# Re-spacing of the embedding gathers and shuffles on GpSimd: a separate schedule for the first tile

A Trainium2 kernel in raw Bass, reviewed for correctness before it was run.

## The reference

~~~python
import numpy as np
import jax
import jax.numpy as jnp
def _softmax(x, axis=-1):
    return jax.nn.softmax(x, axis=axis)
def _gelu(x):
    return jax.nn.gelu(x, approximate=True)
def _silu(x):
    return jax.nn.silu(x)
def _sigmoid(x):
    return jax.nn.sigmoid(x)
def _layernorm(x, axis=-1, eps=1e-05):
    m = jnp.mean(x, axis=axis, keepdims=True)
    v = jnp.var(x, axis=axis, keepdims=True)
    return (x - m) / jnp.sqrt(v + eps)
def _scatter_add(tgt, idx, src, axis=0):
    return tgt.at[idx].add(src)
def _segment_sum(src, seg, n):
    return jax.ops.segment_sum(src, seg, n)
kernel_name = 'mk_rec_standalone_d1_rec_r8_1d18ba'
def setup_inputs(seed: int=0):
    np.random.seed(seed)
    _w = jnp.asarray
    def _rec_inputs():
        import jax
        import jax.numpy as jnp
        _rk = jax.random.key(seed)
        r_X = jax.random.randint(jax.random.fold_in(_rk, 1), (2048, 39), 0, 1000, jnp.int32)
        return r_X
    r_X = _rec_inputs()
    def _L0_rec_setup():
        import jax, jax.numpy as jnp
        import numpy as np
        NUM_FIELDS = 39
        VOCAB_PER_FIELD = 1000
        EMB = 64
        HEADS = 2
        LAYERS = 3
        BATCH = 2048
        FLAT = NUM_FIELDS * EMB
        def _mhsa(x, Wq, Wk, Wv, Wr):
            B, n, D = x.shape
            dh = D // HEADS
            q = (x @ Wq).reshape(B, n, HEADS, dh)
            k = (x @ Wk).reshape(B, n, HEADS, dh)
            v = (x @ Wv).reshape(B, n, HEADS, dh)
            scores = jnp.einsum('bihd,bjhd->bhij', q, k)
            attn = jax.nn.softmax(scores, axis=-1)
            out = jnp.einsum('bhij,bjhd->bihd', attn, v).reshape(B, n, D)
            out = out + x @ Wr
            return jax.nn.relu(out)
        key = jax.random.key(seed)
        ks = jax.random.split(key, 12)
        X = jax.random.randint(ks[0], (BATCH, NUM_FIELDS), 0, VOCAB_PER_FIELD, dtype=jnp.int64 if jax.config.jax_enable_x64 else jnp.int32)
        emb_table = jax.random.normal(ks[1], (NUM_FIELDS * VOCAB_PER_FIELD, EMB), jnp.float32) * 0.05
        WQ = jax.random.normal(ks[2], (LAYERS, EMB, EMB), jnp.float32) * 0.05
        WK = jax.random.normal(ks[3], (LAYERS, EMB, EMB), jnp.float32) * 0.05
        WV = jax.random.normal(ks[4], (LAYERS, EMB, EMB), jnp.float32) * 0.05
        WR = jax.random.normal(ks[5], (LAYERS, EMB, EMB), jnp.float32) * 0.05
        W1 = jax.random.normal(ks[6], (FLAT, 512), jnp.float32) * 0.02
        b1 = jnp.zeros((512,), jnp.float32)
        W2 = jax.random.normal(ks[7], (512, 256), jnp.float32) * 0.02
        b2 = jnp.zeros((256,), jnp.float32)
        W3 = jax.random.normal(ks[8], (256, 1), jnp.float32) * 0.02
        b3 = jnp.zeros((1,), jnp.float32)
        Wlin = jax.random.normal(ks[9], (FLAT, 1), jnp.float32) * 0.02
        return {'X': X, 'emb_table': emb_table, 'WQ': WQ, 'WK': WK, 'WV': WV, 'WR': WR, 'W1': W1, 'b1': b1, 'W2': W2, 'b2': b2, 'W3': W3, 'b3': b3, 'Wlin': Wlin}
    _L0_rec_all = _L0_rec_setup()
    _L0_rec_in = {k: v for k, v in _L0_rec_all.items() if k in ('emb_table', 'WQ', 'WK', 'WV', 'WR', 'W1', 'b1', 'W2', 'b2', 'W3', 'b3', 'Wlin')}
    del _L0_rec_all
    return {'r_X': r_X, 'L0_rec_emb_table': _L0_rec_in['emb_table'], 'L0_rec_WQ': _L0_rec_in['WQ'], 'L0_rec_WK': _L0_rec_in['WK'], 'L0_rec_WV': _L0_rec_in['WV'], 'L0_rec_WR': _L0_rec_in['WR'], 'L0_rec_W1': _L0_rec_in['W1'], 'L0_rec_b1': _L0_rec_in['b1'], 'L0_rec_W2': _L0_rec_in['W2'], 'L0_rec_b2': _L0_rec_in['b2'], 'L0_rec_W3': _L0_rec_in['W3'], 'L0_rec_b3': _L0_rec_in['b3'], 'L0_rec_Wlin': _L0_rec_in['Wlin']}
def reference(r_X, L0_rec_emb_table, L0_rec_WQ, L0_rec_WK, L0_rec_WV, L0_rec_WR, L0_rec_W1, L0_rec_b1, L0_rec_W2, L0_rec_b2, L0_rec_W3, L0_rec_b3, L0_rec_Wlin):
    import jax
    import jax.numpy as jnp
    def _L0_rec_ref(X, emb_table, WQ, WK, WV, WR, W1, b1, W2, b2, W3, b3, Wlin):
        import jax, jax.numpy as jnp
        import numpy as np
        NUM_FIELDS = 39
        VOCAB_PER_FIELD = 1000
        EMB = 64
        HEADS = 2
        LAYERS = 3
        BATCH = 2048
        FLAT = NUM_FIELDS * EMB
        def _mhsa(x, Wq, Wk, Wv, Wr):
            B, n, D = x.shape
            dh = D // HEADS
            q = (x @ Wq).reshape(B, n, HEADS, dh)
            k = (x @ Wk).reshape(B, n, HEADS, dh)
            v = (x @ Wv).reshape(B, n, HEADS, dh)
            scores = jnp.einsum('bihd,bjhd->bhij', q, k)
            attn = jax.nn.softmax(scores, axis=-1)
            out = jnp.einsum('bhij,bjhd->bihd', attn, v).reshape(B, n, D)
            out = out + x @ Wr
            return jax.nn.relu(out)
        offsets = jnp.arange(NUM_FIELDS, dtype=X.dtype) * VOCAB_PER_FIELD
        embed_x = emb_table[X + offsets[None, :]]
        att = embed_x
        for i in range(LAYERS):
            att = _mhsa(att, WQ[i], WK[i], WV[i], WR[i])
        B = att.shape[0]
        att_output = jax.nn.relu(att.reshape(B, FLAT) @ Wlin)
        h = embed_x.reshape(B, FLAT)
        h = jax.nn.relu(h @ W1 + b1)
        h = jax.nn.relu(h @ W2 + b2)
        dnn_output = jax.nn.relu(h @ W3 + b3)
        return jax.nn.sigmoid(att_output + dnn_output)
    y = _L0_rec_ref(r_X, L0_rec_emb_table, L0_rec_WQ, L0_rec_WK, L0_rec_WV, L0_rec_WR, L0_rec_W1, L0_rec_b1, L0_rec_W2, L0_rec_b2, L0_rec_W3, L0_rec_b3, L0_rec_Wlin)
    return y
_drawn_inputs = setup_inputs
def setup_inputs(seed=0):
    import zlib
    import numpy as np
    out = dict(_drawn_inputs(seed))
    spreads = {'L0_rec_b1': (0.0, 0.8), 'L0_rec_b2': (0.0, 0.8)}
    factors = {'L0_rec_emb_table': 8.0,
     'L0_rec_WQ': 8.0,
     'L0_rec_WK': 8.0,
     'L0_rec_WV': 8.0,
     'L0_rec_WR': 8.0,
     'L0_rec_W1': 8.0,
     'L0_rec_W2': 8.0,
     'L0_rec_W3': 8.0,
     'L0_rec_Wlin': 8.0}
    for name, (base, spread) in spreads.items():
        noise = np.random.default_rng([zlib.crc32(name.encode()), seed]).standard_normal(out[name].shape)
        drawn = base * np.exp(spread * noise) if base else spread * noise
        out[name] = jnp.asarray(drawn.astype(out[name].dtype))
    for name, factor in factors.items():
        out[name] = (out[name] * factor).astype(out[name].dtype)
    return out
~~~

## The kernel before

This version passed the check below.

~~~python
import itertools
from contextlib import ExitStack
import concourse.bass as bass
from concourse import mybir
F32 = mybir.dt.float32
F32R = mybir.dt.float32r
I32 = mybir.dt.int32
ALU = mybir.AluOpType
ACTF = mybir.ActivationFunctionType
AX = mybir.AxisListType
def autoint(nc, X, table, WQ, WK, WV, WR, W1, b1, W2, b2, W3, b3, Wlin, out):
    BATCH, F = X.shape
    VOCAB = table.shape[0] // F
    D = table.shape[1]
    L = WQ.shape[0]
    H = 2
    DH = D // H
    N1, N2 = W1.shape[1], W2.shape[1]
    TB = 128
    TILES = BATCH // TB
    NP = TB // 2
    UP = 8
    C = UP * F
    UL = NP // UP
    NU = L * UL
    TOTAL = TILES * NU
    XC = NP * F
    FC = (F + 1) // 2
    LASTW = (F - 2 * (FC - 1)) * D
    BK = 4
    NB = FC // BK
    ER = 10
    HF = H * F
    FOLDS = (F - 1).bit_length()
    KR = 64 + F
    W = 512
    KC = N1 // 128
    EAT = W - TB
    G = UP
    SR = 256
    YR = HF + D
    VS = 3
    PS = 2
    XS = 5
    EXP_AT, PV_AT, NEW_AT = 1, 2, 3
    LEAD = 2
    STEPS = TOTAL + NEW_AT + 1
    H1T_AT = FC - 1
    L2_PARTS = [range(0, KC // 2)] + [range(c, c + 1) for c in range(KC // 2, KC)]
    L2_AT = H1T_AT + 1
    CONVERT_AHEAD = 2
    CR = 3
    WS = 4
    L2_LAST = L2_AT + len(L2_PARTS) - 1
    SUM_AT = 0
    W3_AT = 2
    NEXT = 17
    FIELDS_AT = [2, 2, 2, 2, 2, 2, 2, 2, 1, 2, 0, 2, 0, 2, 2, 0, 2, 2, 2, 0, 2, 2, 2, 2]
    FIRST_FIELDS_AT = [10] + 9 * [2] + [1, 2, 1, 2, 2, 1, 2]
    SHUFFLE_AT = {8: 0, 10: 1, 12: 2, 15: 3, 19: 4}
    LAG = NU - NEXT
    GATHERED = list(itertools.accumulate(FIELDS_AT[NEXT:] + FIELDS_AT[:NEXT]))
    FIRST_GATHERED = list(itertools.accumulate(FIRST_FIELDS_AT))
    def chunk_steps(gathered, first, start):
        steps = []
        for n in range(FC):
            ready = first + next(i for i, done in enumerate(gathered) if done >= min(2 * n + 2, F)) + 1
            steps.append(max(ready, steps[-1] + 1 if steps else start))
        return steps
    CHUNK_STEPS = chunk_steps(GATHERED, -LAG, -3)
    FIRST_CHUNK_STEPS = chunk_steps(FIRST_GATHERED, 0, 0)
    def chunk_at(s):
        if s in FIRST_CHUNK_STEPS:
            return 1, FIRST_CHUNK_STEPS.index(s)
        for t in (s // NU + 1, s // NU + 2):
            at = s - (t - 1) * NU
            if 1 < t < TILES and at in CHUNK_STEPS:
                return t, CHUNK_STEPS.index(at)
        return None
    def fields_at(s):
        if s < len(FIRST_GATHERED):
            return 1, range(FIRST_GATHERED[s] - FIRST_FIELDS_AT[s], FIRST_GATHERED[s])
        t, i = (s + LAG) // NU + 1, (s + LAG) % NU
        n = FIELDS_AT[s % NU]
        return (t, range(GATHERED[i] - n, GATHERED[i])) if 1 < t < TILES else (t, range(0))
    ctx = ExitStack()
    with ctx:
        def sb(name, shape, dt=F32):
            return ctx.enter_context(nc.sbuf_tensor(name, shape, dt))
        def bank(name):
            return ctx.enter_context(nc.psum_tensor(name, [128, W], F32))
        def sem(name):
            return ctx.enter_context(nc.semaphore(name))
        ident = sb("ident", [128, 128])
        ones_c = sb("ones_c", [128, 1])
        w_hi = sb("w_hi", [128, L, 3 * 128], F32R)
        w_lo = sb("w_lo", [128, L, 3 * 128], F32R)
        w1_hi = sb("w1_hi", [128, FC, N1], F32R)
        w1_lo = sb("w1_lo", [128, FC, N1], F32R)
        w2 = sb("w2", [128, KC, N2])
        b1_b = sb("b1_b", [128, N1])
        b2_b = sb("b2_b", [128, N2])
        w3_b = sb("w3_b", [128, N2])
        b3_b = sb("b3_b", [128, 1])
        wl_in = sb("wl_in", [F, 2, D])
        wl = sb("wl", [128, F])
        idx_in = sb("idx_in", [128, TILES, F], I32)
        f_off = sb("f_off", [128, F], I32)
        idx_t = sb("idx_t", [128, 2, F], I32)
        emb = sb("emb", [128, ER, 2 * D])
        embT = sb("embT", [128, 2, FC, TB])
        c_hi = sb("c_hi", [128, CR, TB], F32R)
        c_lo = sb("c_lo", [128, CR, TB], F32R)
        xs = sb("xs", [128, 2, XC])
        w1_in = xs[:, 1, 0:WS * N1].rearrange("q (s n) -> q s n", n=N1)
        x_hi = sb("x_hi", [128, XS, C], F32R)
        x_lo = sb("x_lo", [128, XS, C], F32R)
        w_all = embT[:, 1].rearrange("q c b -> q (c b)")[:, 0:L * (3 * 128 + D)].rearrange("q (l c) -> q l c", l=L)
        yv = sb("yv", [128, L, UP, YR])
        v_sb = sb("v_sb", [KR, VS, H, G, DH])
        v_x = sb("v_x", [KR, VS, G, DH])
        mx = sb("mx", [KR, G, H])
        sd = sb("sd", [KR, G, H, F])
        pe_sb = sd
        den = sb("den", [KR, G, H])
        rd = sb("rd", [KR, G, H])
        pn = sb("pn", [KR, PS, G, H, 64])
        pt = sb("pt", [KR, G, 2, F])
        red = sb("red", [128, TILES * NP])
        w_in = red[0:D, 0:2 * L * D].rearrange("q (k d) -> q k d", d=D)
        wT = red[0:D, 2 * L * D:4 * L * D].rearrange("q (k d) -> q k d", d=D)
        h1 = sb("h1", [128, N1])
        h1T = sb("h1T", [128, KC, 128])
        h2 = sb("h2", [128, N2])
        h2w = sb("h2w", [128, N2])
        dnn = sb("dnn", [128, TILES])
        att_o = sb("att_o", [128, TILES])
        dnn_o = sb("dnn_o", [128, TILES])
        tot = sb("tot", [128, TILES])
        y_out = sb("y_out", [TILES, 128])
        X0, X1, Ob, Mb = (bank(n) for n in ("X0", "X1", "Ob", "Mb"))
        XB = [X0, X1]
        SV = ctx.enter_context(nc.psum_tensor("SV", [128, 4 * W], F32))
        sv_regions = SV[0:KR, :].rearrange("q (g w) -> q g w", w=SR)
        sv_scores = sv_regions[:, :, 0:HF].rearrange("q g (h f) -> q g h f", f=F)
        sv_values = sv_regions[:, :, HF:HF + D].rearrange("q g (h c) -> q h g c", c=DH)
        ld_w = sem("ld_w")
        ld_i = sem("ld_i")
        ld_d = sem("ld_d")
        pre_pool = sem("pre_pool")
        pre_dve = sem("pre_dve")
        pre_pe = sem("pre_pe")
        weights_ready = sem("weights_ready")
        ld_w1 = [sem(f"ld_w1_{k}") for k in range(WS)]
        w1_hi_ready = sem("w1_hi_ready")
        w1_lo_ready = sem("w1_lo_ready")
        c_hi_ready = sem("c_hi_ready")
        c_lo_ready = sem("c_lo_ready")
        idx_ready = sem("idx_ready")
        idx_copied = sem("idx_copied")
        gathered = [sem(f"gathered{k}") for k in range(2 * ER)]
        first_tr_ps = sem("first_tr_ps")
        first_embT = sem("first_embT")
        tr_ps = sem("tr_ps")
        embT_ready = sem("embT_ready")
        shuffled = sem("shuffled")
        l1_ps = sem("l1_ps")
        h1_ready = sem("h1_ready")
        h1T_ps = sem("h1T_ps")
        h1T_ready = sem("h1T_ready")
        l2_ps = sem("l2_ps")
        h2_ready = sem("h2_ready")
        h2w_ready = sem("h2w_ready")
        lin_mult = sem("lin_mult")
        lin_sum = sem("lin_sum")
        dchain = sem("dchain")
        xh_ready = sem("xh_ready")
        xl_ready = sem("xl_ready")
        y_ps = sem("y_ps")
        y_ready = sem("y_ready")
        sv_ps = sem("sv_ps")
        v_ready = sem("v_ready")
        v_moved = [sem(f"v_moved{k}") for k in range(VS)]
        mx_ready = sem("mx_ready")
        sd_ready = sem("sd_ready")
        e_ready = sem("e_ready")
        den_ready = sem("den_ready")
        rd_ready = sem("rd_ready")
        pn_ready = sem("pn_ready")
        t_ps = sem("t_ps")
        pt_ready = sem("pt_ready")
        o_ps = sem("o_ps")
        x_new = sem("x_new")
        fin_pe = sem("fin_pe")
        fin_dve = sem("fin_dve")
        fin_act = sem("fin_act")
        stored = sem("stored")
        LD_W = 16 * (2 + 2 * L + 2 * L + 2)
        LD_D = 16 * 5
        block = ctx.enter_context(nc.Block())
        def regions(j):
            return slice(j * (G // 2), (j + 1) * (G // 2))
        def landed(eng, t, f):
            at = f % (2 * ER)
            eng.wait_ge(gathered[at], 16 * (t * len(range(at, F, 2 * ER)) + f // (2 * ER) + 1))
        def chunk_count(t, n):
            return (t - 1) * FC + n + 1
        def layer_of(u):
            return (u % NU) // UL
        def tile_step(s):
            return s // NU, s % NU
        def outputs(u):
            return u // NU * (NU - UL) + min(u % NU + 1, NU - UL)
        def last_outputs(u):
            return u // NU * UL + max(u % NU + 1 - (NU - UL), 0)
        def x_buffer(l):
            return min(l, 1)
        def weighted_outputs(u):
            return xs[:, 1, layer_cols(u)].rearrange("q (p f) -> q p f", f=F)
        def converted_at(s):
            t, n = tile_step(s + CONVERT_AHEAD + 1)
            return (t, n) if n < FC and t < TILES else None
        def chunk_embedded(eng, t, n):
            if t > 0:
                eng.wait_ge(embT_ready, chunk_count(t, n))
            else:
                eng.wait_ge(first_embT, n // BK + 1)
        def layer_cols(u):
            return slice((u % UL) * C, (u % UL + 1) * C)
        def x_pair(u, e, p):
            at = (u % UL) * C + p * F
            return xs[64 * e:64 * e + D, x_buffer(layer_of(u)), at:at + F]
        def at_least(eng, semaphore, value):
            if value > 0:
                eng.wait_ge(semaphore, value)
        @block.sync
        def _(sp):
            sp.dma_start(idx_in[:], X.rearrange("(t p) f -> p t f", p=TB)).then_inc(ld_i, 16)
            sp.dma_start(w_in[:, 0:L, :], WQ.rearrange("l d c -> d l c")).then_inc(ld_w, 16)
            sp.dma_start(w_in[:, L:2 * L, :], WK.rearrange("l d c -> d l c")).then_inc(ld_w, 16)
            sp.wait_ge(pre_pool, 1)
            for l in range(L):
                for e in range(2):
                    lo = 64 * e
                    sp.dma_start(w_all[lo:lo + D, l, 256 + lo:256 + lo + D], WR[l]).then_inc(ld_w, 16)
                    sp.dma_start(w_all[lo:lo + D, l, 384:384 + D], WV[l]).then_inc(ld_w, 16)
            for e in range(2):
                sp.dma_start(wl_in[:, e, :], Wlin.rearrange("(f d) o -> f (d o)", f=F)).then_inc(ld_w, 16)
            sp.dma_start(w2[:], W2.rearrange("(c p) n -> p c n", p=128)).then_inc(ld_d, 16)
            sp.dma_start(b1_b[:], b1[None, :].to_broadcast([128, N1])).then_inc(ld_d, 16)
            sp.dma_start(b2_b[:], b2[None, :].to_broadcast([128, N2])).then_inc(ld_d, 16)
            sp.dma_start(w3_b[:], W3.rearrange("n o -> o n").to_broadcast([128, N2])).then_inc(ld_d, 16)
            sp.dma_start(b3_b[:], b3[None, :].to_broadcast([128, 1])).then_inc(ld_d, 16)
            for n in range(FC):
                w = LASTW if n == FC - 1 else 128
                at_least(sp, w1_lo_ready, n - WS + 1)
                sp.dma_start(w1_in[0:w, n % WS, :], W1[n * 128:n * 128 + w, :]).then_inc(ld_w1[n % WS], 16)
            for u in range(TOTAL):
                sp.wait_ge(v_ready, 2 * (u + 1))
                for b in range(2):
                    lo, hi = 64 * b, 64 * (1 - b)
                    sp.dma_start(v_x[hi:hi + F, u % VS, :, :], v_sb[lo:lo + F, u % VS, 1 - b, :, :]).then_inc(v_moved[u % VS], 16)
            sp.wait_ge(fin_act, 1)
            sp.dma_start(out.rearrange("(t p) o -> t (p o)", p=128), y_out[:]).then_inc(stored, 16)
            sp.wait_ge(stored, 16)
        def shuffle(eng, t, k, e, odd):
            n = BK - 1 if odd and k == NB - 1 else BK
            src = embT[64 * odd:64 * odd + D, t % 2, k * BK:k * BK + n, NP * e:NP * (e + 1)]
            dst = xs[64 * e:64 * e + D, 0, :].rearrange("q (p f) -> q f p", f=F)
            f0 = 2 * BK * k + odd
            return eng.tensor_copy(dst[:, f0:f0 + 2 * (n - 1) + 1:2, :], src)
        @block.gpsimd
        def _(pool):
            nc.gpsimd.memset(w_all, 0.0).then_inc(pre_pool, 1)
            nc.gpsimd.iota(f_off[:], pattern=[[VOCAB, F]], base=0, channel_multiplier=0).then_inc(pre_pool, 1)
            nc.gpsimd.memset(ident[:], 0.0).then_inc(pre_pool, 1)
            pool.wait_ge(pre_pool, 3)
            nc.gpsimd.affine_select(out=ident[:], in_=ident[:], compare_op=ALU.not_equal, fill=1.0, base=0,
                                    pattern=[[-1, 128]], channel_multiplier=1).then_inc(pre_pool, 1)
            nc.gpsimd.memset(pn[:], 0.0).then_inc(pre_pool, 1)
            def gather(t, f):
                n = f // 2
                if f == 0:
                    nc.gpsimd.tensor_copy(idx_t[:, t % 2, :], idx_in[:, t, :]).then_inc(idx_copied, 1)
                    pool.wait_ge(idx_copied, t + 1)
                before = t * FC + n - ER
                if f % 2 == 0 and 0 <= before < FC:
                    pool.wait_ge(first_tr_ps, before // BK + 1)
                elif f % 2 == 0 and before >= FC:
                    pool.wait_ge(tr_ps, before - FC + 1)
                nc.gpsimd.indirect_dma_start(
                    out=emb[:, n % ER, f % 2 * D:(f % 2 + 1) * D], out_offset=None, in_=table,
                    in_offset=bass.IndirectOffsetOnAxis(ap=idx_t[:, t % 2, f:f + 1], axis=0),
                ).then_inc(gathered[f % (2 * ER)], 16)
            def shuffle_for(t, k):
                pool.wait_ge(embT_ready, (t - 1) * FC + BK * (k + 1))
                pool.wait_ge(sv_ps, 2 * ((t - 1) * NU + UL))
                pool.wait_ge(xl_ready, (t - 1) * NU + UL)
                for e in range(2):
                    for odd in range(2):
                        pool.wait_ge(shuffled, t * NB * 4 + k * 4 + e * 2 + odd)
                        shuffle(nc.gpsimd, t, k, e, odd).then_inc(shuffled, 1)
                pool.wait_ge(shuffled, t * NB * 4 + k * 4 + 4)
            pool.wait_ge(idx_ready, 1)
            for f in range(F):
                gather(0, f)
            pool.wait_ge(first_tr_ps, NB)
            for s in range(TOTAL):
                t, ts = tile_step(s)
                at_least(pool, o_ps, s - PV_AT)
                for f in fields_at(s)[1]:
                    gather(fields_at(s)[0], f)
                shuffles = ts in SHUFFLE_AT and t + 1 < TILES
                if shuffles:
                    for back in range(min(4, s + 1)):
                        for f in fields_at(s - back)[1]:
                            landed(pool, fields_at(s - back)[0], f)
                    shuffle_for(t + 1, SHUFFLE_AT[ts])
        @block.tensor
        def _(pe):
            pe.wait_ge(pre_pool, 5)
            pe.wait_ge(ld_w, LD_W)
            for k in range(2 * L):
                nc.tensor.transpose(X0[0:D, k * D:(k + 1) * D], w_in[:, k, :], ident[0:D, 0:D])
            nc.tensor.transpose(X1[0:128, 0:F], wl_in[:].rearrange("f e d -> f (e d)"),
                                ident[0:F, 0:F]).then_inc(pre_pe, 1)
            pe.wait_ge(pre_dve, 1)
            for l in range(L):
                for h in range(H):
                    for e in range(2):
                        last = nc.tensor.matmul([Ob, Mb][h][64 * e:64 * e + D, l * D:(l + 1) * D],
                                                wT[DH * h:DH * (h + 1), L + l, :],
                                                wT[DH * h:DH * (h + 1), l, :], start=True, stop=True)
            last.then_inc(pre_pe, 1)
            pe.wait_ge(weights_ready, 1)
            pe.wait_ge(ld_d, LD_D)
            def first_embedding(k):
                at_least(pe, first_embT, k)
                for c in range(BK):
                    n = k * BK + c
                    w = LASTW if n == FC - 1 else 128
                    for f in range(2 * n, min(2 * n + 2, F)):
                        landed(pe, 0, f)
                    last = nc.tensor.transpose(Mb[0:w, c * 128:(c + 1) * 128], emb[:, n % ER, 0:w], ident[:])
                last.then_inc(first_tr_ps, 1)
            def embedding(t, n, alone):
                w = LASTW if n == FC - 1 else 128
                for f in range(2 * n, min(2 * n + 2, F)):
                    landed(pe, t, f)
                at_least(pe, embT_ready, chunk_count(t, n) - 1)
                nc.tensor.matmul(Ob[0:w, EAT:EAT + TB], emb[:, n % ER, 0:w], ident[:], start=alone, stop=True,
                                 is_transpose=True, skip_group_check=True).then_inc(tr_ps, 1)
            def first_layer(t, n):
                i = t * FC + n
                pe.wait_ge(c_lo_ready, i + 1)
                if n == 0:
                    at_least(pe, h2_ready, t)
                nc.tensor.matmul(Mb[:], c_lo[:, i % CR, :], w1_hi[:, n, :], start=(n == 0), stop=False)
                nc.tensor.matmul(Mb[:], c_hi[:, i % CR, :], w1_lo[:, n, :], start=False, stop=False)
                return nc.tensor.matmul(Mb[:], c_hi[:, i % CR, :], w1_hi[:, n, :], start=False, stop=(n == FC - 1))
            def dense(t, s):
                if s < FC - 1:
                    last = first_layer(t, s + 1)
                    if s == FC - 2:
                        last.then_inc(l1_ps, 1)
                elif s == H1T_AT:
                    pe.wait_ge(h1_ready, t + 1)
                    for c in range(KC):
                        last = nc.tensor.transpose(Mb[:, c * 128:(c + 1) * 128], h1[:, c * 128:(c + 1) * 128], ident[:])
                    last.then_inc(h1T_ps, 1)
                elif s <= L2_LAST:
                    pe.wait_ge(h1T_ready, t + 1)
                    for c in L2_PARTS[s - L2_AT]:
                        last = nc.tensor.matmul(Mb[:, 0:N2], h1T[:, c, :], w2[:, c, :], start=(c == 0), stop=(c == KC - 1))
                    if s == L2_LAST:
                        last.then_inc(l2_ps, 1)
                elif t + 1 < TILES:
                    first_layer(t + 1, 0)
            def product(out_ps, l, at, slot):
                nc.tensor.matmul(out_ps, w_hi[:, l, at:at + 128], x_lo[:, slot, :], start=True, stop=False)
                nc.tensor.matmul(out_ps, w_lo[:, l, at:at + 128], x_hi[:, slot, :], start=False, stop=False)
                return nc.tensor.matmul(out_ps, w_hi[:, l, at:at + 128], x_hi[:, slot, :], start=False, stop=True)
            def transposes(u, j):
                for g in range(G // 2):
                    last = nc.tensor.transpose(XB[j][0:KR, g * 128:g * 128 + KR],
                                               pn[:, u % PS, j * (G // 2) + g, :, :].rearrange("q h f -> q (h f)")[:, 0:KR],
                                               ident[0:KR, 0:KR])
                last.then_inc(t_ps, 1)
            def scores(u):
                l = layer_of(u)
                for j in range(2):
                    at_least(pe, v_ready, 2 * (u - 1) + j + 1)
                    for pp in range(2):
                        for e, b in ((0, 0), (1, 1), (0, 1), (1, 0)):
                            p = 4 * j + 2 * pp + b
                            at = ((2 * j + e) * 2 + pp) * SR
                            last = nc.tensor.matmul(SV[64 * b:64 * b + F, at:at + YR], x_pair(u, e, p),
                                                    yv[64 * e:64 * e + D, l, p, :],
                                                    start=True, stop=True, skip_group_check=True)
                    last.then_inc(sv_ps, 1)
            def attended(u):
                pe.wait_ge(v_moved[u % VS], 32 * (u // VS + 1))
                for p in range(UP):
                    j, pp, b = p // 4, p % 4 // 2, p % 2
                    if p % 4 == 0:
                        pe.wait_ge(pt_ready, 2 * u + j + 1)
                    for e in range(2):
                        g = (2 * j + e) * 2 + pp
                        for h in range(H):
                            lo, po = 64 * h, 64 * e + DH * h
                            v = v_sb[lo:lo + F, u % VS, h, g, :] if b == h else v_x[lo:lo + F, u % VS, g, :]
                            last = nc.tensor.matmul(Ob[po:po + DH, p * F:(p + 1) * F], v, pt[lo:lo + F, g, b, :],
                                                    start=False, stop=True, skip_group_check=True)
                last.then_inc(o_ps, 1)
            for k in range(NB):
                first_embedding(k)
            pe.wait_ge(first_embT, NB)
            pe.wait_ge(w1_lo_ready, FC)
            first_layer(0, 0)
            for s in range(STEPS):
                t, ts = tile_step(s)
                u = s - PV_AT
                if s < TOTAL:
                    pe.wait_ge(xl_ready, s + 1)
                    for h in range(H):
                        at_least(pe, pt_ready, 2 * (u - 1) + h + 1)
                        product(XB[h][:, 0:C], layer_of(s), h * 128, s % XS).then_inc(y_ps, 1)
                    dense(t, ts)
                if 0 < u <= TOTAL:
                    if layer_of(u - 1) == L - 1:
                        pe.wait_ge(lin_mult, last_outputs(u - 1))
                    else:
                        pe.wait_ge(x_new, outputs(u - 1))
                if 0 <= u < TOTAL:
                    if chunk_at(s - 1):
                        pe.wait_ge(embT_ready, chunk_count(*chunk_at(s - 1)))
                    product(Ob[:, 0:C], layer_of(u), 256, u % XS)
                if chunk_at(s):
                    embedding(*chunk_at(s), u < 0)
                if 0 <= u < TOTAL:
                    pe.wait_ge(pn_ready, u + 1)
                    for j in range(2):
                        pe.wait_ge(y_ready, min(2 * s + j + 1, 2 * TOTAL))
                        transposes(u, j)
                if s < TOTAL:
                    pe.wait_ge(y_ready, 2 * s + 2)
                    scores(s)
                if 0 <= u < TOTAL:
                    attended(u)
            pe.wait_ge(lin_sum, TILES * UL)
            for t in range(TILES):
                for e in range(2):
                    lo = 64 * e
                    last = nc.tensor.matmul(X0[lo:lo + NP, t:t + 1], red[lo:lo + D, t * NP:(t + 1) * NP],
                                            ones_c[lo:lo + D, :], start=True, stop=True)
            last.then_inc(fin_pe, 1)
            pe.wait_ge(fin_dve, 2)
            nc.tensor.transpose(X1[0:TILES, 0:128], tot[:], ident[:]).then_inc(fin_pe, 1)
        @block.scalar
        def _(act):
            def first_embedding(k):
                act.wait_ge(first_tr_ps, k + 1)
                n = BK - 1 if k == NB - 1 else BK
                last = nc.scalar.copy(embT[:, 0, k * BK:k * BK + n, :].rearrange("q c b -> q (c b)"), Mb[:, 0:n * 128])
                if n < BK:
                    last = nc.scalar.copy(embT[0:LASTW, 0, k * BK + n, :], Mb[0:LASTW, n * 128:])
                last.then_inc(first_embT, 1)
            def evacuate_embedding(t, n):
                w = LASTW if n == FC - 1 else 128
                act.wait_ge(tr_ps, chunk_count(t, n))
                nc.scalar.copy(embT[0:w, t % 2, n, :], Ob[0:w, EAT:EAT + TB]).then_inc(embT_ready, 1)
            def split_high(u):
                if u % NU < UL:
                    act.wait_ge(shuffled, (u // NU + 1) * NB * 4)
                else:
                    act.wait_ge(x_new, outputs(u - UL))
                at_least(act, o_ps, u - XS + 1)
                nc.scalar.copy(x_hi[:, u % XS, :], xs[:, x_buffer(layer_of(u)), layer_cols(u)]).then_inc(xh_ready, 1)
            def convert_high(t, n):
                i = t * FC + n
                w = LASTW if n == FC - 1 else 128
                chunk_embedded(act, t, n)
                if i >= CR:
                    at_least(act, o_ps, (i - CR) // FC * NU + (i - CR) % FC - PV_AT)
                    act.wait_ge(c_lo_ready, i - CR + 1)
                nc.scalar.copy(c_hi[0:w, i % CR, :], embT[0:w, t % 2, n, :]).then_inc(c_hi_ready, 1)
            act.wait_ge(weights_ready, 1)
            for k in range(NB):
                for n in range(k * BK, (k + 1) * BK):
                    w = LASTW if n == FC - 1 else 128
                    act.wait_ge(ld_w1[n % WS], 16 * (n // WS + 1))
                    nc.scalar.copy(w1_hi[0:w, n, :], w1_in[0:w, n % WS, :]).then_inc(w1_hi_ready, 1)
                first_embedding(k)
                if k == 0:
                    for n in range(CONVERT_AHEAD + 1):
                        convert_high(0, n)
            for u in range(LEAD):
                split_high(u)
            for s in range(STEPS):
                t, ts = tile_step(s)
                u = s - NEW_AT
                if 0 <= u < TOTAL and layer_of(u) < L - 1:
                    act.wait_ge(o_ps, u + 1)
                    if layer_of(u) == 0:
                        at_least(act, lin_sum, (u // NU - 1) * UL + u % UL + 1)
                    nc.scalar.activation(xs[:, 1, layer_cols(u)], Ob[:, 0:C], ACTF.Relu).then_inc(x_new, 1)
                if chunk_at(s - 1):
                    at_least(act, o_ps, s - PV_AT)
                    evacuate_embedding(*chunk_at(s - 1))
                if s + LEAD < TOTAL:
                    split_high(s + LEAD)
                if s < TOTAL:
                    at_least(act, sv_ps, 2 * s)
                    for h in range(H):
                        act.wait_ge(y_ps, 2 * s + h + 1)
                        nc.scalar.copy(yv[:, layer_of(s), :, h * F:(h + 1) * F],
                                       XB[h][:, 0:C].rearrange("q (p f) -> q p f", f=F)).then_inc(y_ready, 1)
                u = s - EXP_AT
                if 0 <= u < TOTAL:
                    at_least(act, pn_ready, u)
                    act.wait_ge(sd_ready, 2 * u + 2)
                    nc.scalar.activation(pe_sb[:], sd[:], ACTF.Exp).then_inc(e_ready, 1)
                    at_least(act, o_ps, u - VS + 1)
                    for j in range(2):
                        nc.scalar.copy(v_sb[:, u % VS, :, regions(j), :], sv_values[:, :, regions(j), :]).then_inc(v_ready, 1)
                if s < TOTAL and ts == H1T_AT:
                    act.wait_ge(h1T_ps, t + 1)
                    nc.scalar.activation(h1T[:].rearrange("q k b -> q (k b)"), Mb[:], ACTF.Relu).then_inc(h1T_ready, 1)
                u = s - PV_AT
                if 0 <= u < TOTAL:
                    at_least(act, o_ps, u)
                    for j in range(2):
                        act.wait_ge(t_ps, 2 * u + j + 1)
                        nc.scalar.copy(pt[:, j * (G // 2):(j + 1) * (G // 2), :, :].rearrange("q g b f -> q (g b) f"),
                                       XB[j][0:KR, :].rearrange("q (n f) -> q n f", f=64)[:, :, 0:F]).then_inc(pt_ready, 1)
                if converted_at(s):
                    convert_high(*converted_at(s))
            act.wait_ge(fin_pe, 2)
            nc.scalar.activation(y_out[:], X1[0:TILES, 0:128], ACTF.Sigmoid).then_inc(fin_act, 1)
        @block.vector
        def _(dve):
            nc.vector.memset(SV[:], 0.0)
            nc.vector.memset(ones_c[:], 1.0)
            nc.vector.memset(w1_hi[LASTW:, FC - 1, :].bitcast(F32), 0.0)
            nc.vector.memset(w1_lo[LASTW:, FC - 1, :].bitcast(F32), 0.0)
            dve.wait_ge(ld_i, 16)
            dve.wait_ge(pre_pool, 2)
            nc.vector.tensor_tensor(idx_in[:], idx_in[:],
                                    f_off[:, None, :].to_broadcast([128, TILES, F]), ALU.add).then_inc(idx_ready, 1)
            dve.wait_ge(pre_pe, 1)
            nc.vector.tensor_copy(wl[:], X1[:, 0:F])
            nc.vector.tensor_copy(red[0:D, 2 * L * D:4 * L * D], X0[0:D, 0:2 * L * D]).then_inc(pre_dve, 1)
            for l in range(L):
                nc.vector.tensor_copy(yv[:, l, :, HF:YR], w_all[:, l:l + 1, 384:384 + D].to_broadcast([128, UP, D]))
            dve.wait_ge(pre_pe, 2)
            for e in range(2):
                lo = 64 * e
                for h in range(H):
                    last = nc.vector.tensor_copy(
                        w_all[lo:lo + D, :, h * 128 + lo:h * 128 + lo + D],
                        [Ob, Mb][h][lo:lo + D, 0:L * D].rearrange("q (l d) -> q l d", l=L))
            last.then_inc(dchain, 1)
            dve.wait_ge(dchain, 1)
            nc.vector.tensor_copy(w_hi[:], w_all[:, :, 0:384]).then_inc(dchain, 1)
            dve.wait_ge(dchain, 2)
            nc.vector.tensor_tensor(w_lo[:], w_all[:, :, 0:384], w_hi[:], ALU.subtract).then_inc(weights_ready, 1)
            dve.wait_ge(ld_d, LD_D)
            def split_low(u):
                dve.wait_ge(xh_ready, u + 1)
                nc.vector.tensor_tensor(x_lo[:, u % XS, :], xs[:, x_buffer(layer_of(u)), layer_cols(u)], x_hi[:, u % XS, :],
                                        ALU.subtract).then_inc(xl_ready, 1)
            def convert_low(t, n):
                i = t * FC + n
                w = LASTW if n == FC - 1 else 128
                dve.wait_ge(c_hi_ready, i + 1)
                nc.vector.tensor_tensor(c_lo[0:w, i % CR, :], embT[0:w, t % 2, n, :], c_hi[0:w, i % CR, :],
                                        ALU.subtract).then_inc(c_lo_ready, 1)
            for k in range(NB):
                for n in range(k * BK, (k + 1) * BK):
                    w = LASTW if n == FC - 1 else 128
                    dve.wait_ge(w1_hi_ready, n + 1)
                    nc.vector.tensor_tensor(w1_lo[0:w, n, :], w1_in[0:w, n % WS, :], w1_hi[0:w, n, :],
                                            ALU.subtract).then_inc(w1_lo_ready, 1)
                dve.wait_ge(first_embT, k + 1)
                if k == 0:
                    for n in range(CONVERT_AHEAD + 1):
                        convert_low(0, n)
                for e in range(2):
                    for odd in range(2):
                        shuffle(nc.vector, 0, k, e, odd).then_inc(shuffled, 1)
            for u in range(LEAD):
                split_low(u)
            def weighted(u):
                dve.wait_ge(o_ps, u + 1)
                if chunk_at(u + PV_AT):
                    dve.wait_ge(embT_ready, chunk_count(*chunk_at(u + PV_AT)))
                nc.vector.scalar_tensor_tensor(out=weighted_outputs(u),
                                               in0=Ob[:, 0:C].rearrange("q (p f) -> q p f", f=F), scalar=0.0,
                                               in1=wl[:, None, :].to_broadcast([128, UP, F]),
                                               op0=ALU.max, op1=ALU.mult).then_inc(lin_mult, 1)
            def summed(u):
                dve.wait_ge(lin_mult, last_outputs(u))
                at = u // NU * NP + u % UL * UP
                nc.vector.tensor_reduce(red[:, at:at + UP], weighted_outputs(u),
                                        AX.X, ALU.add).then_inc(lin_sum, 1)
            def dense_output(t):
                dve.wait_ge(h2_ready, t + 1)
                nc.vector.scalar_tensor_tensor(out=h2w[:], in0=h2[:], scalar=0.0, in1=w3_b[:],
                                               op0=ALU.max, op1=ALU.mult).then_inc(h2w_ready, 1)
                dve.wait_ge(h2w_ready, t + 1)
                nc.vector.tensor_reduce(dnn[:, t:t + 1], h2w[:], AX.X, ALU.add)
            for s in range(TOTAL):
                t, ts = tile_step(s)
                for j in range(2):
                    dve.wait_ge(sv_ps, 2 * s + j + 1)
                    nc.vector.tensor_reduce(mx[:, regions(j), :], sv_scores[:, regions(j)], AX.X, ALU.max).then_inc(mx_ready, 1)
                at_least(dve, e_ready, s)
                for j in range(2):
                    gs = regions(j)
                    dve.wait_ge(mx_ready, 2 * s + j + 1)
                    nc.vector.tensor_tensor(sd[:, gs], sv_scores[:, gs],
                                            mx[:, gs, :, None].to_broadcast([KR, G // 2, H, F]),
                                            ALU.subtract).then_inc(sd_ready, 1)
                u = s - PV_AT
                if u >= 0 and layer_of(u) == L - 1:
                    weighted(u)
                if s + LEAD < TOTAL:
                    split_low(s + LEAD)
                if converted_at(s):
                    convert_low(*converted_at(s))
                if t > 0 and 0 <= ts - SUM_AT < UL:
                    summed(t * NU - UL + ts - SUM_AT)
                if u >= TOTAL - UL:
                    summed(u)
                dve.wait_ge(e_ready, s + 1)
                nc.vector.tensor_reduce(den[:], pe_sb[:], AX.X, ALU.add).then_inc(den_ready, 1)
                dve.wait_ge(den_ready, s + 1)
                nc.vector.reciprocal(rd[:], den[:]).then_inc(rd_ready, 1)
                dve.wait_ge(rd_ready, s + 1)
                at_least(dve, t_ps, 2 * (s - PS + 1))
                nc.vector.tensor_tensor(pn[:, s % PS, :, :, 0:F], pe_sb[:], rd[:, :, :, None].to_broadcast([KR, G, H, F]),
                                        ALU.mult).then_inc(pn_ready, 1)
                if ts == H1T_AT - 2:
                    dve.wait_ge(l1_ps, t + 1)
                    nc.vector.tensor_tensor(h1[:], Mb[:], b1_b[:], ALU.add).then_inc(h1_ready, 1)
                if ts == L2_LAST - 1:
                    dve.wait_ge(l2_ps, t + 1)
                    nc.vector.tensor_tensor(h2[:], Mb[:, 0:N2], b2_b[:], ALU.add).then_inc(h2_ready, 1)
                if ts == W3_AT and t > 0:
                    dense_output(t - 1)
            dense_output(TILES - 1)
            for u in range(TOTAL - PV_AT, TOTAL):
                weighted(u)
                summed(u)
            dve.wait_ge(fin_pe, 1)
            nc.vector.tensor_scalar(att_o[:], X0[:, 0:TILES], 0.0, None, ALU.max)
            nc.vector.tensor_scalar(dnn_o[:], dnn[:], b3_b[:, 0:1], 0.0, ALU.add, ALU.max).then_inc(fin_dve, 1)
            dve.wait_ge(fin_dve, 1)
            nc.vector.tensor_tensor(tot[:], att_o[:], dnn_o[:], ALU.add).then_inc(fin_dve, 1)
_INS = ["r_X", "L0_rec_emb_table", "L0_rec_WQ", "L0_rec_WK", "L0_rec_WV", "L0_rec_WR", "L0_rec_W1", "L0_rec_b1",
        "L0_rec_W2", "L0_rec_b2", "L0_rec_W3", "L0_rec_b3", "L0_rec_Wlin"]
def kernel(**inputs):
    import numpy as np
    import concourse.bacc as bacc
    from concourse.bass_utils import run_bass_kernel_spmd
    nc = bacc.Bacc("TRN2", target_bir_lowering=False, num_devices=1)
    arrays, args = {}, []
    for name in _INS:
        a = np.ascontiguousarray(inputs[name])
        arrays[name] = a
        args.append(nc.dram_tensor(name, a.shape, mybir.dt.from_np(a.dtype), kind="ExternalInput").ap())
    out = nc.dram_tensor("y", (inputs["r_X"].shape[0], 1), F32, kind="ExternalOutput").ap()
    autoint(nc, *args, out)
    r = run_bass_kernel_spmd(nc, [arrays], core_ids=[0])
    return r.results[0]["y"]
~~~

## The change

The first tile gets its own shuffle schedule, and its prefetch of tile 1 is spread evenly at three fields a step instead of a burst of ten in step 0. Every step that carries a shuffle of blocks 0 to 3 now issues no gathers. In the steady state the single gather at step 8 moves to step 4, so that step 8 holds only its shuffle. A wait on `sv_ps` paces GpSimd during the first steps, before `o_ps` can do so.

~~~diff
--- before.py
+++ after.py
@@ -54,11 +54,12 @@
     L2_LAST = L2_AT + len(L2_PARTS) - 1
     SUM_AT = 0
     W3_AT = 2
     NEXT = 17
-    FIELDS_AT = [2, 2, 2, 2, 2, 2, 2, 2, 1, 2, 0, 2, 0, 2, 2, 0, 2, 2, 2, 0, 2, 2, 2, 2]
-    FIRST_FIELDS_AT = [10] + 9 * [2] + [1, 2, 1, 2, 2, 1, 2]
+    FIELDS_AT = [2, 2, 2, 2, 3, 2, 2, 2, 0, 2, 0, 2, 0, 2, 2, 0, 2, 2, 2, 0, 2, 2, 2, 2]
+    FIRST_FIELDS_AT = 7 * [3] + [2, 0, 2, 0, 2, 2, 0, 2, 2, 2, 2, 0, 2]
     SHUFFLE_AT = {8: 0, 10: 1, 12: 2, 15: 3, 19: 4}
+    FIRST_SHUFFLE_AT = {8: 0, 10: 1, 13: 2, 18: 3, 21: 4}
     LAG = NU - NEXT
     GATHERED = list(itertools.accumulate(FIELDS_AT[NEXT:] + FIELDS_AT[:NEXT]))
     FIRST_GATHERED = list(itertools.accumulate(FIRST_FIELDS_AT))
     def chunk_steps(gathered, first, start):
@@ -306,17 +307,19 @@
                 gather(0, f)
             pool.wait_ge(first_tr_ps, NB)
             for s in range(TOTAL):
                 t, ts = tile_step(s)
+                if s <= PV_AT:
+                    at_least(pool, sv_ps, 2 * s)
                 at_least(pool, o_ps, s - PV_AT)
                 for f in fields_at(s)[1]:
                     gather(fields_at(s)[0], f)
-                shuffles = ts in SHUFFLE_AT and t + 1 < TILES
-                if shuffles:
+                shuffle_at = SHUFFLE_AT if t else FIRST_SHUFFLE_AT
+                if ts in shuffle_at and t + 1 < TILES:
                     for back in range(min(4, s + 1)):
                         for f in fields_at(s - back)[1]:
                             landed(pool, fields_at(s - back)[0], f)
-                    shuffle_for(t + 1, SHUFFLE_AT[ts])
+                    shuffle_for(t + 1, shuffle_at[ts])
         @block.tensor
         def _(pe):
             pe.wait_ge(pre_pool, 5)
             pe.wait_ge(ld_w, LD_W)
~~~

## The check

The check is the build for the chip, then a run in the instruction-level simulator with its race detector on. The run must end, and the outputs must be finite and agree with the reference within bounds. The ways it can end:

A. it passes
B. a data race: two accesses to the same memory (SBUF, PSUM or DRAM) that nothing orders, a PSUM bank conflict among them
C. a semaphore race: a wait that different increments can meet, or an increment or clear that is not ordered with a wait and can change what the wait sees
D. deadlock or hang: instructions wait on each other for ever, whether the build finds the cycle, the simulator stops, or the run times out
E. NaN or inf turns up in an output or on the way
F. wrong values: finite, but they differ from the reference by more than the check allows
G. a read of memory that was never written or still holds another tile's data, or an access out of bounds
H. the build refuses the kernel: no space, an operand or instruction that the hardware rules do not allow, or a check of the builder such as low-precision accumulation
I. the chip stops the program with an error

## The review, before the run

The tables come first, because everything else derives from them. Both field tables still sum to 39. `FIELDS_AT` has 24 entries. `FIRST_FIELDS_AT` used to have 1+9+7 = 17 entries and now has 7+13 = 20. `NEXT` is still 17, so `LAG` is 7.

**Place deserving least trust: the handover from tile 1 to tile 2 in `fields_at` and `chunk_at`.**

`fields_at` returns tile 1 whenever `s < len(FIRST_GATHERED)`. The other branch gives tile 2 from `(s + 7) // 24 + 1 == 2`, that is from s = 17. With 17 entries the two ranges met exactly. With 20 entries, steps 17, 18 and 19 go to tile 1.

Tile 2's share of those steps is `FIELDS_AT[17:20]` = 2, 2, 0, so its fields 0 to 3 are never gathered. At s = 20, i = 3 and `range(4, 6)` is issued first. The index copy under `if f == 0:` is skipped with them. `idx_t[:, 0, :]` therefore still holds tile 0's indices, and `idx_copied` falls one short.

`chunk_at` breaks as well:
- `FIRST_GATHERED` is 3, 6, 9, 12, 15, 18, 21, 23, 23, 25, 25, 27, 29, 29, 31, 33, 35, 37, 37, 39.
- `FIRST_CHUNK_STEPS` becomes 1 to 18, then 20 and 21. It was 1 to 20.
- `CHUNK_STEPS` starts at -3, so tile 2's chunk 0 is due at s = 21.
- The test `if s in FIRST_CHUNK_STEPS` wins at 21 and returns (1, 19). Tile 2's chunk 0 is never transposed or evacuated.

**Trace at the stall.** At s = 22 the tensor engine calls `embedding(2, 1)`.
- `landed(pe, 2, 2)` waits for `gathered[2]` ≥ 16·(2·2+0+1) = 80. Tiles 0 and 1 supplied four increments (f = 2 and 22 each), which is 64. Tile 2's f = 2 was dropped.
- ScalarE's `evacuate_embedding(2, 1)` waits for `tr_ps` ≥ 22, and `tr_ps` is 20.
- Past `landed`, `embT_ready` ≥ `chunk_count(2, 1) - 1` = 21 would fail too. Only 20 chunks are ever evacuated.

`attended(20)` comes after the embedding, so `o_ps` stays at 20. GpSimd passes s = 22 (needs 20) and stops at s = 23 (needs 21). ScalarE stops on `t_ps` ≥ 41 for u = 20. VectorE stops on `sv_ps` ≥ 45. SP stops on `v_ready` for u = 22. No DMA in flight can release any of them.

**Could something fail earlier, in steps 0 to 22?**
- Pacing: `at_least(pool, sv_ps, 2 * s)` needs 2 at s = 1 and 4 at s = 2. `scores(0)` and `scores(1)` supply them and need only tile 1 fields already issued. No cycle.
- `emb` ring: the even field waits and the odd field follows it in program order, even at three a step. Tile 1's f = 20 needs `tr_ps` ≥ 1, given at PE step 1. Tile 2's f = 4 needs `tr_ps` ≥ 13, which is the previous user of slot 2. Safe.
- `gathered[...]`: each reuse comes after a transpose that waited on the earlier landing, so no two DMAs share a count in flight.
- Shuffles at 8, 10, 13, 18, 21 need `embT_ready` 4, 8, 12, 16, 20. The last comes at ScalarE step 22, ahead of `split_high(24)`, which wants `shuffled` ≥ 40. The `xs` buffer is guarded by `sv_ps` ≥ 16 and `xl_ready` ≥ 8. Safe.
- `Ob` bank: there is no chunk at step 19, so no evacuation at ScalarE step 20. `weighted(17)` is ordered against PE by `lin_mult`, and `weighted(19)` waits for `embT_ready` 20. No collision.
- The stale `idx_t` slot is initialised and in range, so those gathers are wrong data but neither a race nor out of bounds. No output is written before the stall.
- Shapes, dtypes and space are unchanged; the `next(...)` searches all succeed, so the build has nothing new to refuse.

Chances: A 2%, B 2%, C 1%, D 92%, E 0%, F 1%, G 1%, H 1%, I 0%.

Forecast: D

## The result

The version deadlocked.

~~~text
DeadlockException: Deadlock detected!
simulate(): machine quiescent with 9 timeline(s) still parked — deadlock:
  core 0 I-1678: parked on SemWait { wait: SyncWait { sync_type: semaphore, id: 169, ant_name: Some("o_ps"), wait_mode: sem_ge_imm, wait_value: Some(21), wait_reg: None }, receive_overhead_ns: 8 }
  core 0 I-178: parked on SemWait { wait: SyncWait { sync_type: semaphore, id: 157, ant_name: Some("v_ready"), wait_mode: sem_ge_imm, wait_value: Some(46), wait_reg: None }, receive_overhead_ns: 0 }
  core 0 I-38790: parked on SemWait { wait: SyncWait { sync_type: semaphore, id: 167, ant_name: Some("t_ps"), wait_mode: sem_ge_imm, wait_value: Some(41), wait_reg: None }, receive_overhead_ns: 8 }
  core 0 I-38792: parked on DeviceAcquire { device: Engine { engine: Activation, component: WAIT_STAGE }, role: OTHER, parts: DeviceParts { mask: 65535, mode: 0 } }
  core 0 I-38795: parked on DeviceAcquire { device: Engine { engine: Activation, component: WAIT_STAGE }, role: OTHER, parts: DeviceParts { mask: 65535, mode: 0 } }
  core 0 I-48872: parked on SemWait { wait: SyncWait { sync_type: semaphore, id: 156, ant_name: Some("sv_ps"), wait_mode: sem_ge_imm, wait_value: Some(45), wait_reg: None }, receive_overhead_ns: 7 }
  core 0 I-48874: parked on DeviceAcquire { device: Engine { engine: DVE, component: WAIT_STAGE }, role: OTHER, parts: DeviceParts { mask: 65535, mode: 0 } }
  core 0 I-48876: parked on DeviceAcquire { device: Engine { engine: DVE, component: WAIT_STAGE }, role: OTHER, parts: DeviceParts { mask: 65535, mode: 0 } }
  core 0 I-7022: parked on SemWait { wait: SyncWait { sync_type: semaphore, id: 119, ant_name: Some("gathered2"), wait_mode: sem_ge_imm, wait_value: Some(80), wait_reg: None }, receive_overhead_ns: 12 }
  Core 0: PE waits for PL, PL waits for PE.
  Core 0: PE is stuck at I-7022 (EventSemaphore, just before kernel.py:354): gathered2 (Sem119) is 64 and must be >= 80. PL I-1728 (DMACopy, kernel.py:292) would add 16, but comes 31 instructions after I-1678, where PL is stuck; 26 more instructions would add to it.
  Core 0: PL is stuck at I-1678 (EventSemaphore, just before kernel.py:292): o_ps (Sem169) is 20 and must be >= 21. PE I-7088 (Matmult, kernel.py:415) would add 1, but comes 60 instructions after I-7022, where PE is stuck; 363 more instructions would add to it.
  Core 0: SP is stuck at I-178 (DMACopy, kernel.py:263): v_ready (Sem157) is 44 and must be >= 46. ACT I-38812 (TensorCopy, kernel.py:528) would add 1, but comes 13 instructions after I-38790, where ACT is stuck; 723 more instructions would add to it.
[cut]
~~~

## The repair

A later version passed the same check. Against the failing version:

~~~diff
--- before.py
+++ after.py
@@ -56,9 +56,9 @@
     W3_AT = 2
     NEXT = 17
     FIELDS_AT = [2, 2, 2, 2, 3, 2, 2, 2, 0, 2, 0, 2, 0, 2, 2, 0, 2, 2, 2, 0, 2, 2, 2, 2]
-    FIRST_FIELDS_AT = 7 * [3] + [2, 0, 2, 0, 2, 2, 0, 2, 2, 2, 2, 0, 2]
+    FIRST_FIELDS_AT = 3 * [4] + 5 * [3] + [0, 2, 0, 2, 2, 0, 2, 2, 2]
     SHUFFLE_AT = {8: 0, 10: 1, 12: 2, 15: 3, 19: 4}
-    FIRST_SHUFFLE_AT = {8: 0, 10: 1, 13: 2, 18: 3, 21: 4}
+    FIRST_SHUFFLE_AT = {8: 0, 10: 1, 13: 2, 19: 3, 21: 4}
     LAG = NU - NEXT
     GATHERED = list(itertools.accumulate(FIELDS_AT[NEXT:] + FIELDS_AT[:NEXT]))
     FIRST_GATHERED = list(itertools.accumulate(FIRST_FIELDS_AT))
~~~

## Why

**Cause.** The line at fault is the new table `FIRST_FIELDS_AT = 7 * [3] + [2, 0, 2, 0, 2, 2, 0, 2, 2, 2, 2, 0, 2]`. It has 7 + 13 = 20 entries, where the old one had 1 + 9 + 7 = 17. `NEXT = 17` and `LAG = NU - NEXT` = 7 still begin tile 2 at step 17, from `(s + LAG) // NU + 1`.

`fields_at` tests `if s < len(FIRST_GATHERED)` first, so steps 17, 18 and 19 go to tile 1. The entries `FIELDS_AT[17:20]` = 2, 2, 0 are therefore lost, and with them tile 2's fields 0 to 3. At step 20, i = 3 and `GATHERED[3]` = 6, so the first gather of tile 2 is `range(4, 6)`.

The same table, whose entry 19 issues fields 37 and 38, moves tile 1's last two chunks. `FIRST_CHUNK_STEPS` becomes 1 to 18, 20 and 21. Tile 2's chunk 0 is due at 24 − 3 = 21, but `if s in FIRST_CHUNK_STEPS` claims that step for (1, 19). Tile 2's chunk 0 is never transposed.

**Arithmetic of the message.**
- The tensor engine at step 22 runs `embedding(2, 1)`, whose `landed` asks `gathered[2]` for 16·(2·2 + 0 + 1) = 80. Tiles 0 and 1 each gave two increments (fields 2 and 22), so it holds 64: "gathered2 (Sem119) is 64 and must be >= 80".
- In tensor-engine code, `attended(20)`, which raises `o_ps` to 21, stands after that embedding in the same step.
- In GpSimd code, the wait `at_least(pool, o_ps, s - PV_AT)` of step 23 asks for 21. The next increment of `gathered[2]`, field 22 of tile 2, falls at step 28, after that wait.

So the tensor engine waits for a gather behind GpSimd's stop, and GpSimd waits for a matmul behind the tensor engine's stop. The others follow: ScalarE on `t_ps` 41 (u = 20), VectorE on `sv_ps` 45 (step 22), and SP on `v_ready` 46 (u = 22).

**Repair.** `3 * [4] + 5 * [3] + [0, 2, 0, 2, 2, 0, 2, 2, 2]` has 17 entries and sums to 39. Tile 1 ends at step 16 and tile 2 starts at 17 with fields 0 and 1. `FIRST_CHUNK_STEPS` becomes 1 to 20, clear of 21. This is a cure: the missing gathers and the missing transpose exist again.

The handover stays implicit, since nothing in the code checks that the table's length equals `NEXT`.

Moving block 3's shuffle from step 18 to 19 is not part of the cure, by reading. Step 18 now gathers two fields of tile 2 and `FIELDS_AT[19]` is 0, so the move keeps the shuffle on a step without gathers. By reading, the shuffle at 18 would also have been satisfiable (not run). The `sv_ps` pacing and the changed `FIELDS_AT` stand unchanged in the passing version.

**Not settled.** No run isolates the two effects. By the code, the lost chunk alone would also stall the tensor engine: `embT_ready` ≥ `chunk_count(2, 1) - 1` = 21 with only 20 evacuations (not run).

## On a chip

By the code the chip would hang too: the waits are in the program, and each increment needed lies behind the other engine's stop. The Trainium skill's page on debugging hangs names unsatisfiable semaphore waits as a usual cause of kernel hangs, reported when the execute times out; no chip run is shown.

## The review in hindsight

The review was right, in letter and in mechanism. The deciding step was to count the entries of the rewritten table, 20 against 17, and compare the count with the step at which the other branch of `fields_at` starts tile 2: "from s = 17. With 17 entries the two ranges met exactly."

It then found the second effect, the clash at step 21 in `chunk_at`, and carried both to a stall with numbers. The tool printed the same values: `gathered2` 64 against 80, `o_ps` 20 against 21, `t_ps` 41, `sv_ps` 45, and `v_ready` waited on for u = 22, which is 46.

Checking that both tables sum to 39 would not have been enough, since they do. The review also checked whether something could fail before step 22 and closed the pacing wait, the `emb` ring and the `Ob` bank; the run agrees that the deadlock came first. No real flaw shows in it.

## What to carry to other kernels

When a schedule is held in tables, check each table's length as well as its sum, and find every constant that assumes the length. Where one branch covers a prologue and another the steady state, write out the last step of the first and the first step of the second; an overlap silently drops work from whichever branch is tested second. Then take each dropped item and ask which wait that still runs counts its increment: the waiting engine stops there unless a later increment can fill the count, and if one can, the wait passes without the item.
